# A change to a kernel

A Trainium2 kernel in raw Bass. Each change is traced through the code before it is run; then its result is given, and at the end why.

## The inputs

From the reference program:

~~~python
kernel_name = 'mk_cond_resid_d4_seqx_r2_4bebe5'
~~~

The reference program's inputs, by name, type and shape:

~~~text
x: float32 [32, 128, 2048]
cond_128: float32 [32, 128]
fside_S_0: float32 [128]
L0_cond_W0: float32 [128, 128]
L0_cond_b0: float32 [128]
L0_cond_W1: float32 [128, 128]
L0_cond_b1: float32 [128]
L0_cond_W2: float32 [128, 8]
L0_cond_b2: float32 [8]
L0_cond_weight: float32 [8, 128, 128, 1]
L0_cond_bias_k: float32 [8, 128]
L1_cond_weight: float32 [128, 32, 9]
L1_cond_c_weight: float32 [128, 128]
L2_cond_W0: float32 [128, 128]
L2_cond_b0: float32 [128]
L2_cond_W1: float32 [128, 128]
L2_cond_b1: float32 [128]
L2_cond_W2: float32 [128, 8]
L2_cond_b2: float32 [8]
L2_cond_weight: float32 [8, 128, 128, 1]
L2_cond_bias_k: float32 [8, 128]
L3_cond_W0: float32 [128, 128]
L3_cond_b0: float32 [128]
L3_cond_W1: float32 [128, 128]
L3_cond_b1: float32 [128]
L3_cond_W2: float32 [128, 8]
L3_cond_b2: float32 [8]
L3_cond_weight: float32 [8, 128, 128, 1]
L3_cond_bias_k: float32 [8, 128]
~~~

## The kernel

This version passes the check below. Lines that stand in the diff are not repeated here, as marked.

~~~python
# ... lines 1 to 3 stand in the diff
F32 = mybir.dt.float32
F32R = mybir.dt.float32r
ALU = mybir.AluOpType
ACT = mybir.ActivationFunctionType
AX_X = mybir.AxisListType.X
P = 128
B = 32
L = 2048
K = 8
PH = 4
G = 4
CG = P // G
T = L // PH
TAPS = 9
SHIFTS = 3
TAPMATS = SHIFTS * PH
NL = 3
OG = 16
NOG = P // OG
MIXES = NL * NOG
NETS = (range(0, 1), range(1, NL))
MIXES_AHEAD = 3
DMA = 16
PAIR = 2
HALVES = 2
# ... lines 29 to 40 stand in the diff
    if value > 0:
        eng.wait_ge(semaphore, value)
def cond_resid_kernel(nc, x, net, b2, consts, mix, bias, conv, c_weight, w3, out):
    with ExitStack() as ctx:
        def sb(name, shape, dt=F32):
            return ctx.enter_context(nc.sbuf_tensor(name, shape, dt))
        def sem(name):
# ... lines 48 to 54 stand in the diff
        x1_lo = two("x1_lo", [P, PH, T + 2], F32R)
# ... lines 56 to 65 stand in the diff
        conv_hi = sb("conv_hi", [P, TAPMATS, P], F32R)
        conv_lo = sb("conv_lo", [P, TAPMATS, P], F32R)
        c0_all = sb("c0_all", [P, B])
        d_all = sb("d_all", [P, B, G])
        e_all = sb("e_all", [P, B])
        consts_sb = sb("consts_sb", [P, P + OG + G + CG])
        eye_sb, mask_sb = consts_sb[:, 0:P], consts_sb[:, P:P + OG]
# ... lines 73 to 79 stand in the diff
        ones_sb = sb("ones_sb", [1, B])
        hid0 = sb("hid0", [P, NL, B])
        hid1 = sb("hid1", [P, NL, B])
        lmax = sb("lmax", [B, NL])
        lsub = sb("lsub", [B, NL, K])
        lexp = sb("lexp", [B, NL, K])
        lsum = sb("lsum", [B, NL])
        linv = sb("linv", [B, NL])
        att = sb("att", [B, NL, K, OG])
        att_hi = sb("att_hi", [P, NL, B], F32R)
        att_lo = sb("att_lo", [P, NL, B])
        att_t = sb("att_t", [K, NL, B])
        c2_att = sb("c2_att", [P, NOG, B])
        def by_og(flat, at):
            return flat[:, at:at + NOG * P].rearrange("p (g m) -> p g m", g=NOG)
        m_flat = m_all[:].rearrange("p n m -> p (n m)")
        mix_f = [by_og(m_flat, NOG * P * n) for n in range(NL)]
        bias2_rows = by_og(m_flat, NOG * P * NL)[0:K]
        rep_flat = m_rep[:].rearrange("p s k g m -> p (s k g m)")
        net_sb = rep_flat[:, 0:NET_COLS]
        w3_sb = by_og(rep_flat, NOG * P)
        x2_flat = [[b[:].rearrange("p g t -> p (g t)") for b in pair] for pair in (x2_hi, x2_lo)]
        mix_parts = [[by_og(x2_flat[half][n // 2], NOG * P * (n % 2)) for half in range(2)] for n in range(NL)]
        def by_batch(flat, at):
# ... lines 104 to 110 stand in the diff
        w2_sb = net_sb[:, N_W2:N_W2 + NL * K].rearrange("p (n k) -> p n k", n=NL)
        b0_sb, b1_sb = net_sb[:, N_B0:N_B0 + NL], net_sb[:, N_B1:N_B1 + NL]
# ... lines 113 to 120 stand in the diff
        mix_loaded = [sem(f"mix_loaded{n}") for n in range(NL)]
        bias_loaded = sem("bias_loaded")
        conv_loaded = sem("conv_loaded")
# ... lines 124 to 130 stand in the diff
        pool_chain = sem("pool_chain")
        h_made = [sem(f"h{n}_made") for n in range(2)]
        gelus = [sem(f"gelus{n}") for n in range(2)]
        logits_made = sem("logits_made")
        logits_less_max = sem("logits_less_max")
        exp_done = sem("exp_done")
        att_ready = sem("att_ready")
        att_made = sem("att_made")
        att_split = sem("att_split")
        att3_ready = sem("att3_ready")
        att_t_made = sem("att_t_made")
        att_t_ready = sem("att_t_ready")
        spread_hi = [sem(f"spread_hi{n}") for n in range(NL)]
        spread_lo = [sem(f"spread_lo{n}") for n in range(NL)]
        mix_split = [sem(f"mix_split{n}") for n in range(NL)]
        mix_made = sem("mix_made")
        mix_out = sem("mix_out")
        c_made = sem("c_made")
        bias_out = sem("bias_out")
        c2_att_ready = sem("c2_att_ready")
        e_made = sem("e_made")
        e_out = sem("e_out")
        m_made = sem("m_made")
        m_out = sem("m_out")
        zero_cols = sem("zero_cols")
        conv_split = sem("conv_split")
        a0_split = sem("a0_split")
        m_split = sem("m_split")
        x_hi_done = sem("x_hi_done")
        x_lo_done = sem("x_lo_done")
        l0_done = sem("l0_done")
        x1_hi_done = sem("x1_hi_done")
        x1_lo_done = sem("x1_lo_done")
        conv_done = sem("conv_done")
        x2_hi_done = sem("x2_hi_done")
        x2_lo_done = sem("x2_lo_done")
        y_done = sem("y_done")
# ... lines 168 to 180 stand in the diff
            def load_half(n, h):
                sp.dma_start(x_sb[n % 2][:, PER * h:PER * (h + 1)],
                             x[n, :, PER * h:PER * (h + 1), :]).then_inc(x_first[h], DMA)
# ... lines 184 to 199 stand in the diff
                sp.dma_start(out[n, :, PER * h:PER * (h + 1), :], y_all[:, k % YBUFS]).then_inc(stored[k % YBUFS], DMA)
            sp.dma_start(net_sb[:, :N_W1], net[:, :N_W1]).then_inc(net_loaded, DMA)
            sp.dma_start(net_sb[:, N_W1:], net[:, N_W1:]).then_inc(net2_loaded, DMA)
            sp.dma_start(b2_sb[:], b2).then_inc(net2_loaded, DMA)
            sp.dma_start(consts_sb[:], consts).then_inc(consts_loaded, DMA)
            sp.dma_start(mix_f[0], mix[:, 0]).then_inc(mix_loaded[0], DMA)
            sp.dma_start(cw_sb[:], c_weight).then_inc(bias_loaded, DMA)
            sp.dma_start(bias_sb[:], bias[:, :NL * P].rearrange("k (n m) -> k n m", n=NL)).then_inc(bias_loaded, DMA)
            load_half(0, 0)
            for n in range(1, NL):
                sp.dma_start(mix_f[n], mix[:, n]).then_inc(mix_loaded[n], DMA)
            load_half(0, 1)
            sp.dma_start(bias2_rows, bias[:, NL * P:].rearrange("k (g m) -> k g m", g=NOG)).then_inc(e_loaded, DMA)
# ... lines 213 to 232 stand in the diff
        def _(pe):
            def hidden(layer, nets):
                pe.wait_ge(net2_loaded if layer else net_loaded, 2 * DMA if layer else DMA)
                for n in nets:
                    if layer:
                        pe.wait_ge(gelus[0], n + 1)
                    w, a = (w1_sb[:, n, :], hid0[:, n, :]) if layer else (w0_sb[:, n, :], cond_sb)
                    pe.matmul(h_ps[layer][n], w, a, start=True, stop=True).then_inc(h_made[layer], 1)
            def logits(part):
                nets = NETS[part]
                ps = logits_ps[part]
                pe.wait_ge(ones_set, 1)
                pe.matmul(ps.rearrange("b n k -> b (n k)"), ones_sb[:], b2_sb[:, K * nets.start:K * nets.stop],
                          start=True, stop=False, skip_group_check=True)
                for n in nets:
                    pe.wait_ge(gelus[1], n + 1)
                    mm = pe.matmul(ps[:, n - nets.start, :], hid1[:, n, :], w2_sb[:, n, :], start=False, stop=True,
                                   skip_group_check=True)
                mm.then_inc(logits_made, 1)
            def attention(part):
                pe.wait_ge(consts_loaded, DMA)
                pe.wait_ge(att_ready, part + 1)
                for n in NETS[part]:
                    mm = pe.matmul(att_ps[n], att[:, n].rearrange("b k o -> b (k o)"), eye_sb[0:B, 0:B], start=True,
                                   stop=True)
                mm.then_inc(att_made, 1)
            def bias_d(groups):
                pe.wait_ge(bias_loaded, 2 * DMA)
                for g in groups:
                    pe.matmul(d_ps[:, g, :], cw_sb[:, g, :], cond_sb, start=True, stop=True)
            def mixture(n):
                layer, o = n // NOG, n % NOG
                if o == 0:
                    pe.wait_ge(mix_split[layer], 2)
                    pe.wait_ge(spread_hi[layer], 1)
                wait(pe, mix_out, n + 1 - RING)
                (w_hi, w_lo), (a_hi, a_lo) = mix_parts[layer], spread[layer]
                for k, (w, a) in enumerate(((w_hi, a_hi), (w_lo, a_hi), (w_hi, a_lo))):
                    if o == 0 and k == 2:
                        pe.wait_ge(spread_lo[layer], 1)
                    mm = pe.matmul(prep_ps[n % RING], w[:, o, :], a.rearrange("p b o -> p (b o)"), start=(k == 0),
                                   stop=(k == 2))
                mm.then_inc(mix_made, 1)
            def pair_product(m):
                if m == 0:
                    pe.wait_ge(mix_out, MIXES)
                wait(pe, m_out, m + 1 - RING)
                for k in range(PAIR):
                    n = PAIR * m + k
                    mm = pe.matmul(prep_ps[m % RING][:, P * k:P * (k + 1)], a23_all[0][:, n, :], a23_all[1][:, n, :],
                                   start=True, stop=True)
                mm.then_inc(m_made, 1)
            def bias_e():
                pe.wait_ge(c2_att_ready, 1)
                pe.wait_ge(bias_out, 2)
                for n in range(1, NL):
                    pe.matmul(e_ps, bias_sb[:, n, :], att_t[:, n, :], start=(n == 1), stop=False)
# ... lines 290 to 308 stand in the diff
                    pe.wait_ge(zero_cols, 4)
                    pe.wait_ge(m_out, B // PAIR)
                pe.wait_ge(x1_lo_done, PH * (n + 1))
                wait(pe, x2_lo_done, PH * (n - 1) + g + 1)
                i, steps = 0, 3 * TAPMATS
                for j in range(TAPMATS):
                    s, q = j // PH, j % PH
                    for w, a in ((conv_hi, x1_hi), (conv_lo, x1_hi), (conv_hi, x1_lo)):
                        mm = pe.matmul(cv_ps[:, g, :], w[rows(g), j, :], a[n % 2][rows(g), q, s:s + T],
                                       start=(i == 0), stop=(i == steps - 1))
                        i += 1
# ... lines 320 to 356 stand in the diff
            logits(0)
            attention(0)
            bias_d(range(0, G // 2))
            hidden(1, NETS[1])
            mixture(0)
            logits(1)
            for n in range(1, MIXES_AHEAD):
# ... lines 364 to 370 stand in the diff
                mixture(n)
            bias_d(range(G // 2, G))
            pe.wait_ge(att_t_ready, 1)
            pe.matmul(c0_ps, bias_sb[:, 0, :], att_t[:, 0, :], start=True, stop=True)
            pe.wait_ge(e_loaded, 2 * DMA)
            for i, n in enumerate(range(NOG, EARLY_MIXES)):
                for g in range(NOG * i // (EARLY_MIXES - NOG), NOG * (i + 1) // (EARLY_MIXES - NOG)):
                    mm = pe.matmul(c2_ps[:, g, :], bias2_rows[:, g, :], att_t[:, 1, :], start=True, stop=True)
# ... lines 379 to 396 stand in the diff
                for layer, (bias, to) in enumerate(((b0_sb, hid0), (b1_sb, hid1))):
                    act.wait_ge(h_made[layer], nets.stop)
                    for n in nets:
                        nc.scalar.activation(to[:, n, :], h_ps[layer][n], ACT.Gelu,
                                             bias=bias[:, n:n + 1]).then_inc(gelus[layer], 1)
                act.wait_ge(logits_less_max, part + 1)
                nc.scalar.activation(lexp[:, nets.start:nets.stop], lsub[:, nets.start:nets.stop],
                                     ACT.Exp).then_inc(exp_done, 1)
            def split_x_hi(h):
                act.wait_ge(x_first[h], DMA)
                nc.scalar.activation(x_hi[h][:], x_sb[0][:, PER * h:PER * (h + 1)], ACT.Identity).then_inc(x_hi_done, 1)
# ... lines 408 to 457 stand in the diff
            for j in range(2):
                for buf in (x1_hi[j], x1_lo[j]):
                    nc.gpsimd.memset(buf[:, :, 0:T + 2:T + 1].bitcast(F32), 0.0).then_inc(zero_cols, 1)
            def spread_part(layer, half):
                src = (att_hi[:].bitcast(F32), att_lo[:])[half][:, layer, :]
                nc.gpsimd.tensor_tensor(spread[layer][half], src.unsqueeze(2).to_broadcast([P, B, OG]),
                                        mask_sb.unsqueeze(1).to_broadcast([P, B, OG]),
                                        ALU.mult).then_inc((spread_hi, spread_lo)[half][layer], 1)
            def split_mix_lo(n):
                pool.wait_ge(mix_loaded[n], DMA)
                pool.wait_ge(mix_split[n], 1)
# ... lines 469 to 483 stand in the diff
                nc.gpsimd.tensor_tensor(m_lo[n % 2][:], src, m_hi[n % 2][:].bitcast(F32),
                                        ALU.subtract).then_inc(m_split, 1)
            split_mix_lo(0)
            pool.wait_ge(consts_loaded, DMA)
            pool.wait_ge(att_split, 2)
            spread_part(0, 1)
            split_mix_lo(1)
            pool.wait_ge(att_split, 4)
            spread_part(1, 0)
            spread_part(1, 1)
            split_mix_lo(2)
            spread_part(2, 0)
            spread_part(2, 1)
            pool.wait_ge(conv_loaded, DMA)
            for q in range(PH):
                centre = conv_f[:, PH + q, rows(q)]
                nc.gpsimd.tensor_tensor(centre, centre, eye32_sb, ALU.add).then_inc(pool_chain, 1)
            pool.wait_ge(pool_chain, PH)
            pool.wait_ge(mix_made, NOG)
# ... lines 503 to 514 stand in the diff
            def after(ins):
                steps[0] += 1
                ins.then_inc(chain, 1)
                dve.wait_ge(chain, steps[0])
            def mix_evacuate(n):
                layer, o = n // NOG, n % NOG
                to = a0_all if layer == 0 else a23_all[layer - 1]
                dve.wait_ge(mix_made, n + 1)
                nc.vector.tensor_tensor(to[:, :, OG * o:OG * (o + 1)],
                                        prep_ps[n % RING].rearrange("p (b o) -> p b o", b=B),
                                        eye_sb[:, OG * o:OG * (o + 1)].unsqueeze(1).to_broadcast([P, B, OG]),
                                        ALU.add).then_inc(mix_out, 1)
            def split_x_lo(n, h):
                dve.wait_ge(x_hi_done, HALVES * n + h + 1)
                nc.vector.tensor_tensor(x_lo[h][:], x_sb[n % 2][:, PER * h:PER * (h + 1)], x_hi[h][:].bitcast(F32),
# ... lines 530 to 552 stand in the diff
                                                   ALU.subtract).then_inc(x2_lo_done, 1)
            def less_maximum(part):
                nets = slice(NETS[part].start, NETS[part].stop)
                dve.wait_ge(logits_made, part + 1)
                after(nc.vector.tensor_reduce(lmax[:, nets], logits_ps[part], AX_X, ALU.max))
                nc.vector.tensor_tensor(lsub[:, nets], logits_ps[part],
                                        lmax[:, nets].unsqueeze(2).to_broadcast([B, len(NETS[part]), K]),
                                        ALU.subtract).then_inc(logits_less_max, 1)
            def normalise(part):
                nets = slice(NETS[part].start, NETS[part].stop)
                shape = [B, len(NETS[part]), K, OG]
                dve.wait_ge(exp_done, part + 1)
                after(nc.vector.tensor_reduce(lsum[:, nets], lexp[:, nets], AX_X, ALU.add))
                after(nc.vector.reciprocal(linv[:, nets], lsum[:, nets]))
                nc.vector.tensor_tensor(att[:, nets], lexp[:, nets].unsqueeze(3).to_broadcast(shape),
                                        linv[:, nets].unsqueeze(2).unsqueeze(3).to_broadcast(shape),
                                        ALU.mult).then_inc(att_ready, 1)
            def split_att(part, src, nets):
                dve.wait_ge(att_made, part + 1)
                nc.vector.tensor_copy(att_hi[:, nets], src).then_inc(att_split, 1)
                dve.wait_ge(att_split, 2 * part + 1)
                nc.vector.tensor_tensor(att_lo[:, nets], src, att_hi[:, nets].bitcast(F32),
                                        ALU.subtract).then_inc(att_split, 1)
            less_maximum(0)
            dve.wait_ge(mix_loaded[0], DMA)
            nc.vector.tensor_copy(mix_parts[0][0], mix_f[0]).then_inc(mix_split[0], 1)
            normalise(0)
            split_att(0, att_ps[0], 0)
            dve.wait_ge(consts_loaded, DMA)
            nc.vector.tensor_tensor(spread[0][0], att_hi[:, 0, :].bitcast(F32).unsqueeze(2).to_broadcast([P, B, OG]),
                                    mask_sb.unsqueeze(1).to_broadcast([P, B, OG]), ALU.mult).then_inc(spread_hi[0], 1)
            mix_evacuate(0)
            less_maximum(1)
            normalise(1)
# ... lines 587 to 602 stand in the diff
                                    fside_sb.unsqueeze(2).to_broadcast([P, G, B]), ALU.add).then_inc(bias_out, 1)
            dve.wait_ge(att3_ready, 1)
            nc.vector.tensor_tensor(c2_att[:], c2_ps, att3_sb[:].unsqueeze(1).to_broadcast([P, NOG, B]),
                                    ALU.mult).then_inc(c2_att_ready, 1)
# ... lines 607 to 637 stand in the diff
    import concourse.bacc as bacc
    from concourse.bass_utils import run_bass_kernel_spmd
    a = {n: np.asarray(v) for n, v in inputs.items()}
    layers = ("L0", "L2", "L3")
    def stack(name, axis):
        return np.stack([a[f"{n}_cond_{name}"] for n in layers], axis=axis)
    taps = a["L1_cond_weight"].reshape(G, CG, CG, TAPS)
    conv = np.zeros((G, CG, SHIFTS, PH, PH, CG), np.float32)
    for s in range(SHIFTS):
        for q in range(PH):
            for p in range(PH):
                k = PH * (s - 1) + q - p + TAPS // 2
                if 0 <= k < TAPS:
                    conv[:, :, s, q, p, :] = taps[:, :, :, k].transpose(0, 2, 1)
    def by_phase(m):
        m = m.reshape(m.shape[0], G, 1, CG)
        return np.broadcast_to(m, (m.shape[0], G, PH, CG)).reshape(m.shape[0], G, P)
    def by_columns(m):
# ... lines 656 to 662 stand in the diff
        "consts": np.concatenate([np.eye(P, dtype=np.float32), np.tile(np.eye(OG, dtype=np.float32), (K, 1)),
                                  by_phase(a["fside_S_0"].reshape(1, P))[0].T,
                                  np.tile(np.eye(CG, dtype=np.float32), (G, 1))], axis=1),
        "mix": np.stack([by_columns(w[0]), by_columns(w[1].transpose(0, 2, 1)), by_columns(w[2])], axis=1),
        "bias": np.concatenate([stack("bias_k", 1).reshape(K, NL * P), np.broadcast_to(
            a["L2_cond_bias_k"].reshape(K, NOG, 1, OG), (K, NOG, K, OG)).reshape(K, NOG * P)], axis=1),
        "w3": by_columns(w[2].transpose(0, 2, 1)),
        "conv": conv.reshape(P, TAPMATS, P),
        "c_weight": by_phase(a["L1_cond_c_weight"].T),
    }
    nc = bacc.Bacc("TRN2", target_bir_lowering=False, num_devices=1)
    arrays, args = {}, []
    for name in _INS:
        v = np.ascontiguousarray(laid[name])
        arrays[f"in_{name}_dram"] = v
        args.append(nc.dram_tensor(f"in_{name}_dram", v.shape, mybir.dt.from_np(v.dtype), kind="ExternalInput").ap())
    args.append(nc.dram_tensor("out_dram", (B, P, PH, T), F32, kind="ExternalOutput").ap())
    cond_resid_kernel(nc, *args)
    got = run_bass_kernel_spmd(nc, [arrays], core_ids=[0]).results[0]["out_dram"]
    return np.ascontiguousarray(got.transpose(0, 1, 3, 2)).reshape(B, P, L)
~~~

## The check

Each version is built for the chip and then run in the instruction-level simulator with its race detector on. The run must end, and the outputs must be finite and agree with the reference within bounds. A version can fail by a data race, a semaphore race, a deadlock, NaN or inf, wrong values, a read of memory that it has not written, or a refusal by the build. The simulator fills memory that was never written with NaN and refuses most reads of bytes that still belong to an earlier tile. The race detector takes semaphore waits and drains, with what follows from them, as order. Queue order serves between TensorE's matmuls and transposes, except in the row-tile case below; on another engine it does not order a compute instruction's write after an earlier compute instruction's read, whatever the distance. It also counts as data races, when nothing orders them, two engines on one PSUM bank and 32-partition quadrant, reads included; two matmuls from different row tiles of one tiling mode into one bank and quadrant; and two Pool instructions in which different Q7 cores both read or both write the same 16 partitions, the cores being counted from each operand's start partition. A wait on an engine's compute instruction covers its earlier compute instructions. Most reads of SBUF or PSUM bytes last written under another tensor's name are refused, padding included.

## Change 1, to the kernel above

~~~diff
--- before.py
+++ after.py
@@ -1,3 +1,4 @@
+import itertools
 from contextlib import ExitStack
 import concourse.bass as bass
 from concourse import mybir
@@ -29,12 +30,14 @@
 PER = PH // HALVES
 REP_DMAS = G * PH
 YBUFS = 4
+CONV_A = 18
+LAG = 3
 N_COND, N_W0, N_B0, N_B1 = 0, B, B + NL * P, B + NL * P + NL
 N_W1 = N_B1 + NL
 N_W2 = N_W1 + NL * P
 NET_COLS = N_W2 + NL * K
 EARLY_MIXES = 11
-PARTS = ((0, 0, range(11, 14)), (0, 1, range(14, 18)), (1, 0, range(18, MIXES)))
+BIAS_MIXES = 14
 def rows(g):
     return slice(CG * g, CG * (g + 1))
 def wait(eng, semaphore, value):
@@ -48,7 +51,7 @@
             return ctx.enter_context(nc.semaphore(name))
         def two(name, shape, dt=F32):
             return [sb(f"{name}{j}", shape, dt) for j in range(2)]
-        x_sb = two("x_sb", [P, PH, T])
+        x_sb = two("x_sb", [P, G, T])
         x_hi = two("x_hi", [P, PER, T], F32R)
         x_lo = two("x_lo", [P, PER, T], F32R)
         x1_hi = two("x1_hi", [P, PH, T + 2], F32R)
@@ -56,10 +59,11 @@
         x2_hi = two("x2_hi", [P, G, T], F32R)
         x2_lo = two("x2_lo", [P, G, T], F32R)
         y_all = sb("y_all", [P, YBUFS, PER, T])
-        a0_hi = two("a0_hi", [P, P], F32R)
-        a0_lo = two("a0_lo", [P, P], F32R)
+        a0_hi = two("a0_hi", [P, G, P], F32R)
+        a0_lo = two("a0_lo", [P, G, P], F32R)
         m_hi = two("m_hi", [P, G, P], F32R)
         m_lo = two("m_lo", [P, G, P], F32R)
+        a0_rep = sb("a0_rep", [P, 2, PAIR, G, P])
         m_rep = sb("m_rep", [P, 2, PAIR, G, P])
         a0_all = sb("a0_all", [P, B, P])
         m_all = sb("m_all", [P, B, P])
@@ -73,7 +77,6 @@
         fside_sb, eye32_sb = consts_sb[:, P + OG:P + OG + G], consts_sb[:, P + OG + G:]
         conv_f = sb("conv_f", [P, TAPMATS, P])
         cw_sb = sb("cw_sb", [P, G, P])
-        a3_all = sb("a3_all", [P, B, P])
         b2_sb = sb("b2_sb", [1, NL * K])
         bias_sb = sb("bias_sb", [K, NL, P])
         att3_sb = sb("att3_sb", [P, B])
@@ -104,7 +107,7 @@
             return flat[:, at:at + B * OG].rearrange("p (b o) -> p b o", b=B)
         spread = [[by_batch(b[:].rearrange("p j m -> p (j m)"), 0) for b in (conv_hi, conv_lo)]]
         spread += [[by_batch(x2_flat[half][1], NOG * P + B * OG * n) for half in range(2)] for n in range(NL - 1)]
-        a23_all = [y_all[:].rearrange("p s q t -> p (s q t)").rearrange("p (n m) -> p n m", n=B), a3_all]
+        a23_all = [y_all[:].rearrange("p s q t -> p (s q t)").rearrange("p (n m) -> p n m", n=B), m_all]
         cond_sb = net_sb[:, N_COND:N_COND + B]
         w0_sb = net_sb[:, N_W0:N_W0 + NL * P].rearrange("p (n m) -> p n m", n=NL)
         w1_sb = net_sb[:, N_W1:N_W1 + NL * P].rearrange("p (n m) -> p n m", n=NL)
@@ -113,8 +116,7 @@
         def banks(name, n):
             return ctx.enter_context(nc.psum_tensor(name, [P, n, T], F32))
         cv_ps = banks("cv_ps", G)
-        l0_ps = banks("l0_ps", 2)
-        y_ps = banks("y_ps", 2)
+        aux_ps = banks("aux_ps", G)
         net_loaded = sem("net_loaded")
         net2_loaded = sem("net2_loaded")
         consts_loaded = sem("consts_loaded")
@@ -124,7 +126,8 @@
         e_loaded = sem("e_loaded")
         x_loaded = [sem(f"x_loaded{j}") for j in range(2)]
         x_first = [sem(f"x_first{j}") for j in range(2)]
-        rep_loaded = [sem(f"rep_loaded{j}") for j in range(2)]
+        a0_rep_loaded = [sem(f"a0_rep_loaded{j}") for j in range(2)]
+        m_rep_loaded = [sem(f"m_rep_loaded{j}") for j in range(2)]
         stored = [sem(f"stored{j}") for j in range(YBUFS)]
         ones_set = sem("ones_set")
         chain = sem("chain")
@@ -168,13 +171,13 @@
         y_out = sem("y_out")
         prep_ps = [cv_ps[:, 2, :], cv_ps[:, 3, :], cv_ps[:, 0, :], cv_ps[:, 1, :]]
         RING = len(prep_ps)
-        h_ps = [[cv_ps[:, h, 0:B]] + [y_ps[:, h, B * n:B * (n + 1)] for n in range(NL - 1)] for h in range(2)]
+        h_ps = [[cv_ps[:, h, 0:B]] + [aux_ps[:, 2 + h, B * n:B * (n + 1)] for n in range(NL - 1)] for h in range(2)]
         logits_ps = [cv_ps[0:B, 2, 0:K].rearrange("b (n k) -> b n k", k=K),
-                     y_ps[0:B, 0, 128:128 + (NL - 1) * K].rearrange("b (n k) -> b n k", k=K)]
-        d_ps = y_ps[:, 1, 96:96 + G * B].rearrange("p (g n) -> p g n", g=G)
-        c2_ps = y_ps[:, 1, 256:256 + NOG * B].rearrange("p (g n) -> p g n", g=NOG)
-        c0_ps, e_ps = y_ps[:, 0, 256:256 + B], y_ps[:, 0, 256 + B:256 + 2 * B]
-        att_ps = [l0_ps[:, 0, 0:B], l0_ps[:, 1, 0:B], l0_ps[:, 1, B:2 * B]]
+                     aux_ps[0:B, 2, 128:128 + (NL - 1) * K].rearrange("b (n k) -> b n k", k=K)]
+        d_ps = aux_ps[:, 3, 96:96 + G * B].rearrange("p (g n) -> p g n", g=G)
+        c2_ps = aux_ps[:, 3, 256:256 + NOG * B].rearrange("p (g n) -> p g n", g=NOG)
+        c0_ps, e_ps = aux_ps[:, 2, 256:256 + B], aux_ps[:, 2, 256 + B:256 + 2 * B]
+        att_ps = [aux_ps[:, 0, 0:B], aux_ps[:, 1, 0:B], aux_ps[:, 1, B:2 * B]]
         block = ctx.enter_context(nc.Block())
         @block.sync
         def _(sp):
@@ -184,16 +187,20 @@
             def load(n):
                 wait(sp, x_lo_done, HALVES * (n - 1))
                 sp.dma_start(x_sb[n % 2][:], x[n]).then_inc(x_loaded[n % 2], DMA)
-            def replicate(pair, phases):
-                if pair >= B // PAIR:
-                    return
-                sp.wait_ge(m_out, pair + 1)
-                wait(sp, m_split, 2 * PAIR * (pair - 1))
+            def replicate(src, dst, loaded, pair, phases):
                 for p in phases:
                     for g in range(G):
-                        sp.dma_start(m_rep[rows(p), pair % 2, :, g, :],
-                                     m_all[rows(g), PAIR * pair:PAIR * (pair + 1), :]).then_inc(
-                                         rep_loaded[pair % 2], DMA)
+                        sp.dma_start(dst[rows(p), pair % 2, :, g, :],
+                                     src[rows(g), PAIR * pair:PAIR * (pair + 1), :]).then_inc(loaded[pair % 2], DMA)
+            def replicate_a0(pair, phases):
+                if pair < B // PAIR:
+                    wait(sp, a0_split, 2 * PAIR * (pair - 1))
+                    replicate(a0_all, a0_rep, a0_rep_loaded, pair, phases)
+            def replicate_m(pair, phases):
+                if pair < B // PAIR:
+                    sp.wait_ge(m_out, pair + 1)
+                    wait(sp, m_split, 2 * PAIR * (pair - 1))
+                    replicate(m_all, m_rep, m_rep_loaded, pair, phases)
             def store(n, h):
                 k = HALVES * n + h
                 sp.wait_ge(y_out, PH * n + PER * (h + 1))
@@ -213,20 +220,23 @@
             sp.dma_start(w3_sb, w3).then_inc(e_loaded, DMA)
             sp.dma_start(conv_f[:], conv).then_inc(conv_loaded, DMA)
             load(1)
+            sp.wait_ge(mix_out, NOG)
+            replicate_a0(0, range(PH))
+            replicate_a0(1, range(PH))
             load(2)
             sp.wait_ge(e_made, 1)
             sp.wait_ge(bias_out, 2)
-            replicate(0, range(PH))
+            replicate_m(0, range(PH))
+            load(3)
             for n in range(B + 2):
-                if n + 3 < B:
-                    load(n + 3)
-                pair, part = (n + 2) // 2, range(PER * (n % 2), PER * (n % 2 + 1))
-                replicate(pair, part[:1])
-                if 0 <= n - 2:
-                    store(n - 2, 1)
-                replicate(pair, part[1:])
+                part = range(PER * (n % 2), PER * (n % 2 + 1))
+                replicate_a0(n // 2 + 2, part)
+                replicate_m(n // 2 + 1, part)
+                if n + 4 < B:
+                    load(n + 4)
                 if 0 <= n - 1 < B:
                     store(n - 1, 0)
+                    store(n - 1, 1)
             for j in range(YBUFS):
                 sp.wait_ge(stored[j], DMA * (HALVES * B // YBUFS))
         @block.tensor
@@ -290,19 +300,25 @@
                 for g in range(NOG):
                     mm = pe.matmul(e_ps, w3_sb[:, g, :], c2_att[:, g, :], start=False, stop=(g == NOG - 1))
                 mm.then_inc(e_made, 1)
-            def layer0(n, h):
-                if n == 0 and h == 0:
+            def layer0_steps(n, p):
+                if n == 0 and p == 0:
                     pe.wait_ge(att_split, 4)
-                    pe.wait_ge(att3_ready, 1)
                     pe.wait_ge(att_t_ready, 1)
+                    pe.wait_ge(e_out, 1)
                 pe.wait_ge(a0_split, 2 * (n + 1))
-                pe.wait_ge(x_lo_done, HALVES * n + h + 1)
-                for k in range(PER):
-                    q = PER * h + k
-                    wait(pe, x1_lo_done, PH * n + q - 1)
-                    for i, (w, a) in enumerate(((a0_hi, x_hi), (a0_lo, x_hi), (a0_hi, x_lo))):
-                        mm = pe.matmul(l0_ps[:, k, :], w[n % 2][:], a[h][:, k, :], start=(i == 0), stop=(i == 2))
-                    mm.then_inc(l0_done, 1)
+                wait(pe, y_out, PH * (n - 3) + p + 1)
+                i, steps = 0, 3 * G
+                for g in range(G):
+                    h = g // PER
+                    if g % PER == 0:
+                        pe.wait_ge(x_lo_done, HALVES * n + h + 1)
+                    for w, a in ((a0_hi, x_hi), (a0_lo, x_hi), (a0_hi, x_lo)):
+                        mm = pe.matmul(aux_ps[:, p, :], w[n % 2][rows(p), g, :], a[h][rows(p), g % PER, :],
+                                       start=(i == 0), stop=(i == steps - 1))
+                        i += 1
+                        if i == steps:
+                            mm.then_inc(l0_done, 1)
+                        yield
             def conv_steps(n, g):
                 if n == 0 and g == 0:
                     pe.wait_ge(conv_split, 2)
@@ -320,37 +336,38 @@
                         if i == steps:
                             mm.then_inc(conv_done, 1)
                         yield
-            def out_bank(n, p):
-                return (l0_ps if n == B - 1 and p >= PER else y_ps)[:, p % PER, :]
             def out_steps(n, p):
                 pe.wait_ge(m_split, 2 * (n + 1))
                 pe.wait_ge(x2_lo_done, PH * (n + 1))
-                if n < B - 1 or p < PER:
-                    wait(pe, y_out, PH * n + p - 1)
+                if n + 2 < B:
+                    pe.wait_ge(x1_lo_done, PH * (n + 2) + p + 1)
+                else:
+                    pe.wait_ge(y_out, PH * (n - 1) + p + 1)
                 i, steps = 0, 3 * G
                 for g in range(G):
                     for w, a in ((m_hi, x2_hi), (m_lo, x2_hi), (m_hi, x2_lo)):
-                        mm = pe.matmul(out_bank(n, p), w[n % 2][rows(p), g, :], a[n % 2][rows(p), g, :],
+                        mm = pe.matmul(aux_ps[:, p, :], w[n % 2][rows(p), g, :], a[n % 2][rows(p), g, :],
                                        start=(i == 0), stop=(i == steps - 1))
                         i += 1
                         if i == steps:
                             mm.then_inc(y_done, 1)
                         yield
-            def lane(n, g):
-                if g >= PER and 0 <= n - 2 < B - 1:
-                    yield from out_steps(n - 2, g)
-                if n < B:
-                    yield from conv_steps(n, g)
-                if g < PER and 0 <= n - 1 < B - 1 or n == B + 1:
-                    yield from out_steps(min(n, B) - 1, g)
-            def turn(n):
-                quads = [lane(n, g) for g in range(G)]
-                slot, busy = 0, True
-                while busy:
-                    busy = sum([next(q, True) is None for q in quads]) > 0
-                    slot += 1
-                    if slot == 3 * G and n + 1 < B:
-                        layer0(n + 1, 1)
+            def lane(g):
+                for _ in range(LAG * g):
+                    yield
+                for n in range(B):
+                    if n + 1 < B:
+                        yield from layer0_steps(n + 1, g)
+                    conv = conv_steps(n, g)
+                    if 0 < n < B - 1:
+                        yield from itertools.islice(conv, CONV_A)
+                        yield from out_steps(n - 1, g)
+                    yield from conv
+                yield from out_steps(B - 2, g)
+                yield from out_steps(B - 1, g)
+            def in_turn(quads):
+                while sum([next(q, True) is None for q in quads]):
+                    pass
             hidden(0, NETS[0])
             hidden(0, NETS[1])
             hidden(1, NETS[0])
@@ -364,7 +381,7 @@
                 mixture(n)
             attention(1)
             for n in range(NL):
-                mm = pe.matmul(l0_ps[0:K, 1, 128 + B * n:128 + B * (n + 1)], att[:, n, :, 0], eye_sb[0:B, 0:B],
+                mm = pe.matmul(aux_ps[0:K, 1, 128 + B * n:128 + B * (n + 1)], att[:, n, :, 0], eye_sb[0:B, 0:B],
                                start=True, stop=True)
             mm.then_inc(att_t_made, 1)
             for n in range(MIXES_AHEAD, NOG):
@@ -379,18 +396,14 @@
                 if n == EARLY_MIXES - 1:
                     mm.then_inc(c_made, 1)
                 mixture(n)
-            for i, (n, h, mixes) in enumerate(PARTS):
-                layer0(n, h)
-                if i == 1:
+            for m in range(EARLY_MIXES, MIXES):
+                if m == BIAS_MIXES:
                     bias_e()
-                for m in mixes:
-                    mixture(m)
+                mixture(m)
+            in_turn([layer0_steps(0, p) for p in range(PH)])
             for m in range(B // PAIR):
                 pair_product(m)
-            for n in range(B + 2):
-                turn(n)
-                if n + 2 < B:
-                    layer0(n + 2, 0)
+            in_turn([lane(g) for g in range(G)])
         @block.scalar
         def _(act):
             for part, nets in enumerate(NETS):
@@ -408,50 +421,43 @@
             def split_mix_hi(n):
                 act.wait_ge(mix_loaded[n], DMA)
                 nc.scalar.activation(mix_parts[n][0], mix_f[n], ACT.Identity).then_inc(mix_split[n], 1)
-            def x1_out(n, h):
-                for k in range(PER):
-                    q = PER * h + k
-                    act.wait_ge(l0_done, PH * n + q + 1)
-                    nc.scalar.activation(x1_hi[n % 2][:, q, 1:T + 1], l0_ps[:, k, :], ACT.Identity,
+            def x1_out(n):
+                for p in range(PH):
+                    act.wait_ge(l0_done, PH * n + p + 1)
+                    nc.scalar.activation(x1_hi[n % 2][:, p, 1:T + 1], aux_ps[:, p, :], ACT.Identity,
                                          bias=c0_all[:, n:n + 1]).then_inc(x1_hi_done, 1)
-            def x2_out(n, groups):
-                for g in groups:
+            def x2_out(n):
+                for g in range(G):
                     act.wait_ge(conv_done, PH * n + g + 1)
                     nc.scalar.activation(x2_hi[n % 2][:, g, :], cv_ps[:, g, :], ACT.Identity,
                                          bias=d_all[:, n, g:g + 1]).then_inc(x2_hi_done, 1)
-            def evacuate_y(n, h):
-                k = HALVES * n + h
-                wait(act, stored[k % YBUFS], DMA * (k // YBUFS))
-                for p in range(PER * h, PER * (h + 1)):
+            def evacuate_y(n):
+                for p in range(PH):
+                    k = HALVES * n + p // PER
+                    if p % PER == 0:
+                        wait(act, stored[k % YBUFS], DMA * (k // YBUFS))
                     act.wait_ge(y_done, PH * n + p + 1)
-                    bank = l0_ps if n == B - 1 and h else y_ps
-                    nc.scalar.activation(y_all[:, k % YBUFS, p % PER, :], bank[:, p % PER, :], ACT.Identity,
+                    nc.scalar.activation(y_all[:, k % YBUFS, p % PER, :], aux_ps[:, p, :], ACT.Identity,
                                          bias=e_all[:, n:n + 1]).then_inc(y_out, 1)
             split_mix_hi(1)
             split_x_hi(0)
             split_mix_hi(2)
             split_x_hi(1)
             act.wait_ge(bias_out, 2)
-            for n, h, _ in PARTS:
-                x1_out(n, h)
+            x1_out(0)
             for m in range(B // PAIR):
                 act.wait_ge(m_made, m + 1)
                 nc.scalar.activation(m_all[:, PAIR * m:PAIR * (m + 1), :].rearrange("p n m -> p (n m)"),
                                      prep_ps[m % RING][:, 0:PAIR * P], ACT.Identity).then_inc(m_out, 1)
             act.wait_ge(e_out, 1)
-            for n in range(B + 2):
-                if 0 <= n - 2:
-                    evacuate_y(n - 2, 1)
+            for n in range(B + 1):
+                if 0 < n:
+                    x2_out(n - 1)
                 if n + 1 < B:
-                    x1_out(n + 1, 1)
-                if n < B:
-                    x2_out(n, range(0, PER))
-                if 0 <= n - 1 < B:
-                    evacuate_y(n - 1, 0)
-                if n < B:
-                    x2_out(n, range(PER, G))
-                if n + 2 < B:
-                    x1_out(n + 2, 0)
+                    x1_out(n + 1)
+                if 0 < n < B:
+                    evacuate_y(n - 1)
+            evacuate_y(B - 1)
         @block.gpsimd
         def _(pool):
             nc.gpsimd.memset(ones_sb[:], 1.0).then_inc(ones_set, 1)
@@ -469,15 +475,18 @@
                 nc.gpsimd.tensor_tensor(mix_parts[n][1], mix_f[n], mix_parts[n][0].bitcast(F32),
                                         ALU.subtract).then_inc(mix_split[n], 1)
             def split_a0(n):
+                pair = n // PAIR
+                src = a0_rep[:, pair % 2, n % PAIR]
+                pool.wait_ge(a0_rep_loaded[pair % 2], DMA * REP_DMAS * (pair // 2 + 1))
                 wait(pool, l0_done, PH * (n - 1))
-                nc.gpsimd.tensor_copy(a0_hi[n % 2][:], a0_all[:, n, :]).then_inc(a0_split, 1)
+                nc.gpsimd.tensor_copy(a0_hi[n % 2][:], src).then_inc(a0_split, 1)
                 pool.wait_ge(a0_split, 2 * n + 1)
-                nc.gpsimd.tensor_tensor(a0_lo[n % 2][:], a0_all[:, n, :], a0_hi[n % 2][:].bitcast(F32),
+                nc.gpsimd.tensor_tensor(a0_lo[n % 2][:], src, a0_hi[n % 2][:].bitcast(F32),
                                         ALU.subtract).then_inc(a0_split, 1)
             def split_m(n):
                 pair = n // PAIR
                 src = m_rep[:, pair % 2, n % PAIR]
-                pool.wait_ge(rep_loaded[pair % 2], DMA * REP_DMAS * (pair // 2 + 1))
+                pool.wait_ge(m_rep_loaded[pair % 2], DMA * REP_DMAS * (pair // 2 + 1))
                 wait(pool, y_done, PH * (n - 1))
                 nc.gpsimd.tensor_copy(m_hi[n % 2][:], src).then_inc(m_split, 1)
                 pool.wait_ge(m_split, 2 * n + 1)
@@ -503,12 +512,12 @@
             nc.gpsimd.tensor_copy(conv_hi[:], conv_f[:]).then_inc(conv_split, 1)
             pool.wait_ge(conv_split, 1)
             nc.gpsimd.tensor_tensor(conv_lo[:], conv_f[:], conv_hi[:].bitcast(F32), ALU.subtract).then_inc(conv_split, 1)
-            pool.wait_ge(a0_split, 4)
-            split_a0(2)
+            split_a0(0)
+            split_a0(1)
             for n in range(B):
+                if n + 2 < B:
+                    split_a0(n + 2)
                 split_m(n)
-                if n + 3 < B:
-                    split_a0(n + 3)
         @block.vector
         def _(dve):
             steps = [0]
@@ -530,23 +539,17 @@
                                         ALU.subtract).then_inc(x_lo_done, 1)
             def split_x(n, h):
                 dve.wait_ge(x_loaded[n % 2], DMA * ((n + 1) // 2 if n % 2 else n // 2))
-                wait(dve, l0_done, PH * (n - 1) + PER * (h + 1))
+                wait(dve, l0_done, PH * n)
                 nc.vector.tensor_copy(x_hi[h][:], x_sb[n % 2][:, PER * h:PER * (h + 1)]).then_inc(x_hi_done, 1)
                 split_x_lo(n, h)
-            def split_a0(n):
-                nc.vector.tensor_scalar(a0_hi[n % 2][:], a0_all[:, n, :], 1.0, None, ALU.mult).then_inc(a0_split, 1)
-                dve.wait_ge(a0_split, 2 * n + 1)
-                nc.vector.tensor_tensor(a0_lo[n % 2][:], a0_all[:, n, :], a0_hi[n % 2][:].bitcast(F32),
-                                        ALU.subtract).then_inc(a0_split, 1)
-            def x1_out(n, h):
-                for k in range(PER):
-                    q = PER * h + k
-                    dve.wait_ge(x1_hi_done, PH * n + q + 1)
-                    nc.vector.scalar_tensor_tensor(x1_lo[n % 2][:, q, 1:T + 1], l0_ps[:, k, :], c0_all[:, n:n + 1],
-                                                   x1_hi[n % 2][:, q, 1:T + 1].bitcast(F32), ALU.add,
+            def x1_out(n):
+                for p in range(PH):
+                    dve.wait_ge(x1_hi_done, PH * n + p + 1)
+                    nc.vector.scalar_tensor_tensor(x1_lo[n % 2][:, p, 1:T + 1], aux_ps[:, p, :], c0_all[:, n:n + 1],
+                                                   x1_hi[n % 2][:, p, 1:T + 1].bitcast(F32), ALU.add,
                                                    ALU.subtract).then_inc(x1_lo_done, 1)
-            def x2_out(n, groups):
-                for g in groups:
+            def x2_out(n):
+                for g in range(G):
                     dve.wait_ge(x2_hi_done, PH * n + g + 1)
                     nc.vector.scalar_tensor_tensor(x2_lo[n % 2][:, g, :], cv_ps[:, g, :], d_all[:, n, g:g + 1],
                                                    x2_hi[n % 2][:, g, :].bitcast(F32), ALU.add,
@@ -587,16 +590,14 @@
             for n in range(1, MIXES_AHEAD):
                 mix_evacuate(n)
             dve.wait_ge(att_t_made, 1)
-            split_att(1, l0_ps[:, 1, 0:2 * B].rearrange("p (n b) -> p n b", b=B), slice(1, NL))
+            split_att(1, aux_ps[:, 1, 0:2 * B].rearrange("p (n b) -> p n b", b=B), slice(1, NL))
             nc.vector.tensor_copy(att3_sb[:], att_ps[2]).then_inc(att3_ready, 1)
-            nc.vector.tensor_copy(att_t[:], l0_ps[0:K, 1, 128:128 + NL * B].rearrange("k (n b) -> k n b",
+            nc.vector.tensor_copy(att_t[:], aux_ps[0:K, 1, 128:128 + NL * B].rearrange("k (n b) -> k n b",
                                                                                       n=NL)).then_inc(att_t_ready, 1)
             for n in range(MIXES_AHEAD, NOG):
                 mix_evacuate(n)
                 if n == NOG // 2:
                     split_x_lo(0, 0)
-            dve.wait_ge(mix_out, NOG)
-            split_a0(0)
             dve.wait_ge(c_made, 1)
             nc.vector.tensor_copy(c0_all[:], c0_ps).then_inc(bias_out, 1)
             nc.vector.tensor_tensor(d_all[:].rearrange("p n g -> p g n"), d_ps,
@@ -607,31 +608,23 @@
             for n in range(NOG, EARLY_MIXES):
                 mix_evacuate(n)
             split_x_lo(0, 1)
+            for n in range(EARLY_MIXES, MIXES):
+                if n == BIAS_MIXES:
+                    dve.wait_ge(e_made, 1)
+                    nc.vector.tensor_copy(e_all[:], e_ps).then_inc(e_out, 1)
+                mix_evacuate(n)
             dve.wait_ge(bias_out, 2)
-            x1_out(0, 0)
+            x1_out(0)
             split_x(1, 0)
-            split_a0(1)
-            for n in PARTS[0][2]:
-                mix_evacuate(n)
-            x1_out(0, 1)
             split_x(1, 1)
-            for n in PARTS[1][2]:
-                mix_evacuate(n)
-            dve.wait_ge(e_made, 1)
-            nc.vector.tensor_copy(e_all[:], e_ps).then_inc(e_out, 1)
-            x1_out(1, 0)
-            for n in PARTS[2][2]:
-                mix_evacuate(n)
-            for n in range(B):
+            for n in range(B + 1):
+                if 0 < n:
+                    x2_out(n - 1)
                 if n + 1 < B:
-                    x1_out(n + 1, 1)
+                    x1_out(n + 1)
                 if n + 2 < B:
                     split_x(n + 2, 0)
                     split_x(n + 2, 1)
-                x2_out(n, range(0, PER))
-                x2_out(n, range(PER, G))
-                if n + 2 < B:
-                    x1_out(n + 2, 0)
 _INS = ["x", "net", "b2", "consts", "mix", "bias", "conv", "c_weight", "w3"]
 def kernel(**inputs):
     import numpy as np
@@ -656,7 +649,7 @@
         return m.reshape(K, NOG, OG, P).transpose(0, 2, 1, 3).reshape(K * OG, NOG, P)
     w = [a[f"{n}_cond_weight"][..., 0] for n in layers]
     laid = {
-        "x": a["x"].reshape(B, P, T, PH).transpose(0, 1, 3, 2),
+        "x": a["x"].reshape(B, G, CG, T, PH).transpose(0, 4, 2, 1, 3).reshape(B, P, G, T),
         "net": np.concatenate([a["cond_128"].T, stack("W0", 1).reshape(P, NL * P), stack("b0", 1), stack("b1", 1),
                                stack("W1", 1).reshape(P, NL * P), stack("W2", 1).reshape(P, NL * K)], axis=1),
         "b2": stack("b2", 0).reshape(1, NL * K),
~~~

### Trace

1. The diff in order.
- New import `itertools`, `CONV_A = 18`, `LAG = 3`, `BIAS_MIXES = 14`; `PARTS` goes.
- `x_sb` becomes [P, G, T]; `a0_hi`/`a0_lo` gain a G dim; `a0_rep` is added; `a3_all` goes and `a23_all[1]` is now `m_all`.
- `l0_ps` and `y_ps` merge into `aux_ps` with 4 banks; old l0 banks 0-1 become aux 0-1, old y banks 0-1 become aux 2-3.
- `rep_loaded` becomes `a0_rep_loaded` and `m_rep_loaded`; SP gets `replicate_a0`, and loads and stores move.
- PE: `layer0_steps` on row tiles, new bank waits in `out_steps`, `lane` over all batches with a skew, `in_turn`.
- ACT, Pool, DVE: loops reordered; `split_a0` moves wholly to Pool.
- Host: `x` laid out as (phase, c) by group.

2. Space. `a3_all` frees 32·128·4 = 16384 B per partition. `a0_rep` takes 2·2·4·128·4 = 8192 B, and four a0 buffers grow by 1536 B each, 6144 B. The sum shrinks by 2048 B. PSUM is 4 + 4 banks, all 8, as before.

3. Does the new layout compute the same product? `transpose(0, 4, 2, 1, 3)` gives partition 32·phase + c, free (g, t). `w[n % 2][rows(p), g, :]` holds rows 32g.. of a0, because the replicate copies `src[rows(g), ...]` into `dst[rows(p), pair % 2, :, g, :]`. Twelve matmuls sum over g into `aux_ps[:, p, :]`, which is phase p of all 128 channels. The values agree.

4. May a3 live in `m_all`? Those bytes hold `mix_f` and `bias2_rows`. The first overwrite is `mix_evacuate(16)`, after `mix_made` 17. Mixture 16 waited `mix_split[2]` at 2, which covers ACT's and Pool's splits; the DVE read of `mix_f[0]` is behind `mix_split[0]`, then `mix_made`; the c2 matmuls are earlier on PE. `pair_product(m)` reads columns 2m and 2m+1 before ACT, waiting `m_made`, writes those columns. Closed.

5. Aux banks in the preparation. `layer0_steps(0, 0)` waits `att_split` 4, `att_t_ready` 1, `e_out` 1. On DVE, `e_out` follows every copy from d, c2, c0 and att; ACT's gelu reads are behind `gelus`. `bias_e` comes at m = 14 on PE and DVE waits `e_made` before `mix_evacuate(14)`, so the two agree.

6. a0 replication. SP waits `mix_out` 8, then pairs 0 and 1 go to slots 0 and 1. Pair 2 waits `a0_split` 4, meaning n = 0, 1 are done, and these waited 256 on slot 0. Pair 3 waits 8. No increment can meet an older wait. `a0_hi[n % 2]` is rewritten after `l0_done` PH·(n−1), and `x_hi` after `l0_done` PH·n.

7. Lane timing. Each `next` issues one matmul per lane; lane g starts 3g turns late. For 0 < n < 31 a trip starting at turn b on lane 0 is: layer0(n+1) b..b+11 (absent at n = 31), 18 conv steps, out(n−1) b+30..b+41, 18 more conv steps to b+59. Trip 0 has 48 turns. Lane 3 is 9 turns later. Each aux bank p is written only from row tile p, so no two row tiles meet in one bank.

8. First trips. Trip 1: conv(1,0) at turn 60 needs `x1_lo_done` 8 (layer0(1,3) ended at turn 20) and `x2_lo_done` 1 (conv(0,0) ended at 47). out(0,0) at turn 78 waits `x1_lo_done` 9, which is layer0(2,0) evacuated; that one ended at 59. layer0(3,0) waits `y_out` 1. ACT does x2_out(0), x1_out(2), evacuate_y(0), and each input is already issued when PE waits.

9. Middle trip. At b+60 layer0(n+2,0) waits `y_out` PH·(n−1)+1; out(n−1,0) ended at b+41. conv(n+1,0) at b+72 needs `x2_lo_done` PH·n+1, which on ACT stands behind evacuate_y(n−1); that needs `y_done` through lane 3, issued at b+50, before b+72. The skew leaves room here. Are x1 buffers overwritten early? conv(n−1,3) ends at b+8 and layer0(n+1,0) at b+11, so `l0_done` covers the reads.

10. Last trip, n = 31. `0 < n < B - 1` is false, so conv(31,0) runs whole at b..b+35, then the tail: `yield from out_steps(B - 2, g)` at b+36..b+47, then `out_steps(B - 1, g)` at b+48. Lane 1 issues out(30,1) at b+39..b+50, lane 2 at b+42..b+53, lane 3 at b+45..b+56.

11. What does out(31,0) wait for at b+48? `pe.wait_ge(x2_lo_done, PH * (n + 1))` is 128. That needs DVE `x2_out(31)`, which waits `x2_hi_done` 128, from ACT `x2_out(31)`. conv(31,3) ended at b+44, so its input exists. Where is that call on ACT? The loop is `for n in range(B + 1)`: at n = 31 it does `x2_out(30)`, no x1_out, then `if 0 < n < B: evacuate_y(n - 1)`, so evacuate_y(30); only n = 32 calls `x2_out(31)`.

12. Can evacuate_y(30) finish with PE stopped at b+48? It waits `y_done` 4·30 + p + 1. For p = 0 it is 121, given by the last matmul of out(30,0) at b+47. For p = 1 it is 122, given at `i == steps` of out(30,1), at b+50. That matmul stands behind lane 0's wait in PE's one instruction stream; the Trainium skill's PSUM page says matmuls start and complete in program order, and its reordering covers only weight loads. A waiting instruction is not overtaken by the later matmuls.

13. Is there another source? `y_done` is incremented only in `out_steps`, so it holds at 121. `x2_hi_done` stays at 124, `x2_lo_done` at 124. The cycle: PE at out(31,0) needs ACT `x2_out(31)`; ACT stands in `evacuate_y(30)`, p = 1, needing PE's turn b+50. No timing alters it, since each engine's order is fixed.

14. Turn count recheck: generators yield once after each matmul, and `yield from` adds no turn between parts; `islice` stops after 18 without taking a nineteenth. Lane 0's first step of out(31) is thus exactly 12 turns after out(30,0)'s first, while lane 1's last step comes 14 turns after. The margin is missing by 3 turns even for lane 1.

15. Remaining places. SP: load(4) waits `x_lo_done` 6, from split_x(2) after `l0_done` 8, reachable; `replicate_m(2)` waits `m_split` 4, reachable. x2 buffers: out(n−2,3) is issued before conv(n,0) ends, so `conv_done` covers the reads.

16. Weighing: traced accesses are ordered and the values fit through batch 29. The tail, where the out products of batches 30 and 31 run back to back with the skew, makes PE and ACT wait on each other on every schedule. The forecast is a deadlock near the end of the run.

Verdict before the run: it deadlocks (chance of passing: 4 in 100).

### Result

The version deadlocked.

~~~text
DeadlockException: Deadlock detected!
simulate(): machine quiescent with 10 timeline(s) still parked — deadlock:
  Core 0: ACT waits for PE, PE waits for DVE, DVE waits for ACT.
  Core 0: ACT is stuck at I-10755 (Activation, kernel.py:440): y_done (Sem167) is 121 and must be >= 122. PE I-9827 (Matmult, kernel.py:349) would add 1, but comes 10 instructions after I-9817, where PE is stuck; 6 more instructions would add to it.
  Core 0: PE is stuck at I-9817 (EventSemaphore, just before kernel.py:349): x2_lo_done (Sem166) is 124 and must be >= 128. DVE I-12041 (TensorScalarPtr, kernel.py:554) would add 1, but DVE is stuck at it; 3 more instructions would add to it.
  Core 0: DVE is stuck at I-12041 (TensorScalarPtr, kernel.py:554): x2_hi_done (Sem165) is 124 and must be >= 125. ACT I-10762 (Activation, kernel.py:432) would add 1, but comes 4 instructions after I-10755, where ACT is stuck; 3 more instructions would add to it.
  Core 0: PL is stuck at I-12062 (EventSemaphore, just after kernel.py:493): barrier_Pool_Activation_PE_DVE_SP_gather (Sem96) is 0 and must be >= 4. ACT I-12053 (Drain, just after kernel.py:440) would add 1, but comes 15 instr
~~~

## Trying a fix

Steps 11 to 13 found this: PE I-9817 is out(31,0) waiting for `x2_lo_done` 128, held at 124; ACT I-10755 is `evacuate_y(30)`, p = 1, with `y_done` 121 of 122. A repair can put `x2_out(31)` ahead of `evacuate_y(30)` on ACT; DVE's order already suits.

~~~diff
--- before.py
+++ after.py
@@ -456,6 +456,7 @@
                 if n + 1 < B:
                     x1_out(n + 1)
-                if 0 < n < B:
+                if 0 < n < B - 1:
                     evacuate_y(n - 1)
+            evacuate_y(B - 2)
             evacuate_y(B - 1)
         @block.gpsimd
~~~

ACT now runs `x2_out(31)` once conv(31,3) ends at b+44. Before that turn PE needs only `x2_out(30)` and `evacuate_y(29)`, both earlier on ACT. Then out(31,p) waits `y_out` 121 + p, and out(30,p) ended one turn before each wait. `split_m(31)` needs `y_done` 120, already there. No buffer or count changes. The remaining risk is a race or wrong value that the stopped run did not reach. Chance of passing: 91 in 100.

The patched version passed the check.

The run confirms that the tail ends and that its outputs agree; the patched version was not run on a chip. The patch cures the fault: only ACT's order changes, with no new wait. `evacuate_y(30)` moves behind `x2_out(31)`, whose matmuls PE issues first anyway. The forecast's "once conv(31,3) ends at b+44" fits only its last group: group 0 may start after b+35. Its "PE needs only" leaves out one call on ACT: conv(31,g) also waits `x1_lo_done` 128, from `x1_out(31)`, which stands earlier on ACT as well. No other printed place needs mending.

## Why change 1 failed

The deciding rule is that each engine meets its waits in program order, so work placed behind a wait cannot release it. It comes from the code and the message. A chip would hang too (not run): the Trainium skill's debugging page lists unsatisfiable semaphore waits as a cause of hangs. Before the change, `turn(n)` drained all lanes before the next turn, and out(31) had turn B + 1 to itself.

The trace in hindsight. Steps 10 to 13 decided it, by the true cause.

Step 7 is false as worded: "Each aux bank p is written only from row tile p". That holds inside the lanes. In the preparation, `attention` and the `att_t` transposes write aux banks 0 and 1 from operands on partitions 0 to 31, and `hidden` and `logits` for nets 1 and 2, `bias_d`, the c0 and c2 matmuls and `bias_e` write banks 2 and 3. The waits in `layer0_steps(0, 0)` come after those.

The first result settles the tail; the pass of the patched version supports the space and layout findings in the simulator.

To carry over. When a skewed interleaving of PE lanes replaces turns that end together, run the drain trips by hand: for each PE wait, check that the ACT call it needs does not stand behind an evacuation whose matmuls are issued after that wait.
